# A change to a kernel

A Trainium2 kernel in Tile for eight cores. Each change is traced through the code before it is run; then its result is given, and at the end why.

## The inputs

From the reference program:

~~~python
kernel_name = 'mk_sandwich_d1_jaxref_r4_25b3a3'
~~~

The reference program's inputs, by name, type and shape, before any split over the cores:

~~~text
L0_attn_x: bfloat16 [16, 512, 256]
L0_attn_proj_local: bfloat16 [256, 256]
L0_attn_proj_global: bfloat16 [256, 256]
L0_attn_Wl_in: bfloat16 [768, 256]
L0_attn_bl_in: bfloat16 [768]
L0_attn_Wl_out: bfloat16 [256, 256]
L0_attn_bl_out: bfloat16 [256]
L0_attn_Wg_in: bfloat16 [768, 256]
L0_attn_bg_in: bfloat16 [768]
L0_attn_Wg_out: bfloat16 [256, 256]
L0_attn_bg_out: bfloat16 [256]
L0_attn_fusion_w: bfloat16 [2]
L0_attn_ln_gamma: bfloat16 [256]
L0_attn_ln_beta: bfloat16 [256]
L0_ffn_w_router: bfloat16 [256, 32]
L0_ffn_w_gate: bfloat16 [32, 256, 256]
L0_ffn_w_up: bfloat16 [32, 256, 256]
L0_ffn_w_down: bfloat16 [32, 256, 256]
~~~

## The kernel

This version passes the check below.

~~~python
import numpy as np
import ml_dtypes
import concourse.bass as bass
from concourse import mybir
F32 = mybir.dt.float32
BF = mybir.dt.bfloat16
I32 = mybir.dt.int32
U32 = mybir.dt.uint32
ACT = mybir.ActivationFunctionType
OP = mybir.AluOpType
AX = mybir.AxisListType
GROUPS = [list(range(8))]
CAP = 320
SAFE = 76.0
def input_shard_spec():
    ax = ("core_a", "core_b", "hbm")
    return {
        "L0_ffn_w_gate": (ax, None, None),
        "L0_ffn_w_up": (ax, None, None),
        "L0_ffn_w_down": (ax, None, None),
    }
def kernel(tc, ins, outs):
    nc = tc.nc
    bf = ml_dtypes.bfloat16
    pid = nc.partition_id()
    out = outs[0]
    rr, qq = np.meshgrid(np.arange(128), np.arange(128), indexing="ij")
    cb = np.zeros((128, 1024), np.float32)
    cb[:, 0:128] = np.eye(128)
    cb[:, 128:256] = rr <= qq
    cb[:, 256:384] = rr > qq
    cb[:, 384:512] = rr > qq
    cb[:, 512:640] = np.where(rr > qq, np.e, 1.0)
    cb[:, 640:768] = (rr // 16) == (qq // 16)
    cb[:, 768:896] = np.arange(128)[None]
    cb[:, 896:1024] = qq > rr
    cb_d = nc.inline_tensor(cb.astype(bf), name="c_bf")
    cf = np.zeros((128, 256), np.float32)
    cf[:, 0] = (np.arange(128) % 32 < 16)
    cf[:, 1] = (np.arange(128) % 32 >= 16)
    cf[:, 2] = np.arange(128)
    cf[:, 3] = 1e-5
    cf[:, 8:40] = np.arange(32)[None]
    cf[:, 40:50] = np.arange(10)[None]
    cf[:, 52:56] = 5000.0 - 1.0 + CAP * np.arange(4)[None]
    cf[:, 64:128] = np.arange(64)[None]
    cf[:, 128:160] = -0.5
    cf_d = nc.inline_tensor(cf, name="c_f32")
    pc = np.zeros((8, 128, 32), np.float32)
    for r in range(8):
        pc[r, :, 0:4] = 4 * r + np.arange(4)[None]
        pc[r, :, 16:32] = (np.arange(16) < 2 * r)[None]
    pc_d = nc.inline_tensor(pc, name="c_core")
    rows_d = [nc.dram_tensor(f"rows{w}", [256, 256], BF) for w in range(4)]
    T = nc.dram_tensor("tokens_all", [8192, 256], BF)
    Fl = nc.dram_tensor("f_local", [1280, 256], BF)
    Fa = nc.dram_tensor("f_all", [10240, 256], BF)
    ol = nc.dram_tensor("o_local", [1024, 256], BF)
    oa = nc.dram_tensor("o_all", [8192, 256], BF)
    with (
        tc.tile_pool(name="const", bufs=1) as cp,
        tc.tile_pool(name="work", bufs=2) as wp,
        tc.tile_pool(name="big", bufs=1) as bp,
        tc.tile_pool(name="pt", bufs=5) as ptp,
        tc.tile_pool(name="psS", bufs=2, space=bass.MemoryType.PSUM) as psS,
        tc.tile_pool(name="psO", bufs=2, space=bass.MemoryType.PSUM) as psO,
        tc.tile_pool(name="psM", bufs=2, space=bass.MemoryType.PSUM) as psM,
    ):
        def misc():
            return psM.tile([128, 512], F32, name="misc")
        def miscb(shape):
            return psM.tile(shape, BF, name="misc")
        xs = cp.tile([128, 8, 256], BF, name="xs")
        xv = ins["L0_attn_x"].rearrange("b s d -> (b s) d").rearrange("(w r t p) d -> r p w t d", w=4, r=8, t=2, p=128)
        def load_x(w):
            nc.sync.dma_start(out=xs[:, 2 * w:2 * w + 2, :], in_=xv[bass.ds(pid, 1), :, w].rearrange("a p t d -> (a p) t d"))
        nc.scalar.preload_act_table_set("natural_log_exp_and_others")
        cbt = cp.tile([128, 1024], BF, name="cbt")
        nc.scalar.dma_start(out=cbt[:], in_=cb_d[:, :])
        ident = cbt[:, 0:128]
        incl = cbt[:, 128:256]
        names = ("local", "global")
        proj = [cp.tile([128, 2, 256], BF, name=f"proj{t}") for t in range(2)]
        win = [cp.tile([128, 6, 256], BF, name=f"win{t}") for t in range(2)]
        wout = [cp.tile([128, 2, 256], BF, name=f"wout{t}") for t in range(2)]
        binr = [cp.tile([1, 768], BF, name=f"binr{t}") for t in range(2)]
        bor = [cp.tile([1, 256], BF, name=f"bor{t}") for t in range(2)]
        def load_win(q, t):
            q.dma_start(out=win[t][:], in_=ins[f"L0_attn_W{names[t][0]}_in"].rearrange("(n p) j -> p n j", p=128))
        def load_proj(q, t):
            q.dma_start(out=proj[t][:], in_=ins[f"L0_attn_proj_{names[t]}"].rearrange("(i p) j -> p i j", p=128))
        load_win(nc.sync, 0)
        load_proj(nc.scalar, 0)
        load_x(0)
        load_x(1)
        load_x(2)
        load_x(3)
        cft = cp.tile([128, 256], F32, name="cft")
        nc.gpsimd.dma_start(out=cft[:], in_=cf_d[:, :])
        fw = cp.tile([128, 2], BF, name="fw")
        nc.gpsimd.dma_start(out=fw[:], in_=ins["L0_attn_fusion_w"].rearrange("(o d) -> o d", o=1).to_broadcast([128, 2]))
        for t in range(2):
            nc.scalar.dma_start(out=binr[t][:], in_=ins[f"L0_attn_b{names[t][0]}_in"].rearrange("(o d) -> o d", o=1))
        load_win(nc.sync, 1)
        load_proj(nc.scalar, 1)
        for t in range(2):
            nc.sync.dma_start(out=wout[t][:], in_=ins[f"L0_attn_W{names[t][0]}_out"].rearrange("(n p) j -> p n j", p=128))
            nc.gpsimd.dma_start(out=bor[t][:], in_=ins[f"L0_attn_b{names[t][0]}_out"].rearrange("(o d) -> o d", o=1))
        gam = cp.tile([128, 256], BF, name="gam")
        nc.gpsimd.dma_start(out=gam[:], in_=ins["L0_attn_ln_gamma"].rearrange("(o d) -> o d", o=1).to_broadcast([128, 256]))
        bet = cp.tile([128, 256], BF, name="bet")
        nc.gpsimd.dma_start(out=bet[:], in_=ins["L0_attn_ln_beta"].rearrange("(o d) -> o d", o=1).to_broadcast([128, 256]))
        wr = cp.tile([128, 2, 32], BF, name="wr")
        nc.sync.dma_start(out=wr[:], in_=ins["L0_ffn_w_router"].rearrange("(i p) e -> p i e", p=128))
        pct = cp.tile([128, 32], F32, name="pct")
        nc.sync.dma_start(out=pct[:], in_=pc_d[bass.ds(pid, 1)].rearrange("a p c -> (a p) c"))
        wg = cp.tile([128, 4, 2, 256], BF, name="wg")
        wu = cp.tile([128, 4, 2, 256], BF, name="wu")
        wd = cp.tile([128, 4, 2, 256], BF, name="wd")
        ones = cp.tile([128, 128], BF, name="ones")
        nc.gpsimd.memset(ones[:], 1.0)
        onesf = cp.tile([1, 128], F32, name="onesf")
        nc.vector.memset(onesf[:], 1.0)
        V = [cp.tile([128, 8, 16, 17], BF, name=f"V{t}") for t in range(2)]
        Ve = cp.tile([128, 4, 16, 17], BF, name="Ve")
        for t in range(2):
            nc.gpsimd.memset(V[t][:, :, :, 16:17], 1.0)
        em0 = cp.tile([128, 2], BF, name="em0")
        nc.vector.tensor_copy(out=em0[:], in_=cft[:, 0:2])
        em1 = cp.tile([128, 2], BF, name="em1")
        zw = cp.tile([128, 512], BF, name="zw")
        nc.vector.memset(zw[:], 0.0)
        for _ in range(10):
            ps = psS.tile([128, 2, 512], F32, name="S")
            nc.tensor.matmul(ps[:, 0, :], lhsT=zw[:, 0:128], rhs=zw[:], start=True, stop=True, skip_group_check=True)
        def transp(dst, src, k=128):
            nc.tensor.transpose(dst, src, ident[0:k, 0:k])
        wf = [cp.tile([128, 2, 768], BF, name=f"wf{t}") for t in range(2)]
        wo_t = [cp.tile([128, 2, 256], BF, name=f"wo{t}") for t in range(2)]
        oTt = [cp.tile([128, 2, 256], BF, name=f"woT{t}") for t in range(2)]
        bcol = [cp.tile([128, 6], F32, name=f"bcol{t}") for t in range(2)]
        bvc = [cp.tile([128, 2], BF, name=f"bvc{t}") for t in range(2)]
        gmax = cp.tile([128, 2, 2], F32, name="gmax")
        def fold(ty):
            pT = bp.tile([128, 2, 256], BF, name="pT")
            wT = bp.tile([128, 2, 768], BF, name="wT")
            ps = miscb([128, 2, 2, 128])
            for j in range(2):
                for i in range(2):
                    transp(ps[:, j, i, :], proj[ty][:, i, j * 128:(j + 1) * 128])
            nc.scalar.copy(out=pT[:].rearrange("p j (i d) -> p j i d", i=2), in_=ps[:])
            for j in range(2):
                ps = miscb([128, 6, 128])
                for n in range(6):
                    transp(ps[:, n, :], win[ty][:, n, j * 128:(j + 1) * 128])
                nc.vector.tensor_copy(out=wT[:, j, :].rearrange("p (n d) -> p n d", n=6), in_=ps[:])
            pb = misc()
            for n in range(6):
                nc.tensor.matmul(pb[:, n:n + 1], lhsT=binr[ty][:, n * 128:(n + 1) * 128], rhs=ones[0:1, 0:1], start=True, stop=True, skip_group_check=True)
            nc.vector.tensor_scalar(out=bcol[ty][:, 0:2], in0=pb[:, 0:2], scalar1=0.25, scalar2=None, op0=OP.mult)
            nc.vector.tensor_copy(out=bcol[ty][:, 2:6], in_=pb[:, 2:6])
            for i in range(2):
                psq = misc()
                for j in range(2):
                    nc.tensor.matmul(psq[:, 0:256], lhsT=pT[:, j, i * 128:(i + 1) * 128], rhs=wT[:, j, 0:256], start=(j == 0), stop=(j == 1))
                nc.scalar.mul(wf[ty][:, i, 0:256], psq[:, 0:256], 0.25)
                psk = misc()
                for j in range(2):
                    nc.tensor.matmul(psk[:], lhsT=pT[:, j, i * 128:(i + 1) * 128], rhs=wT[:, j, 256:768], start=(j == 0), stop=(j == 1))
                nc.vector.tensor_copy(out=wf[ty][:, i, 256:768], in_=psk[:])
        def bound(ty):
            bq = wp.tile([1, 256], BF, name="bq")
            nc.vector.tensor_scalar(out=bq[:], in0=binr[ty][:, 0:256], scalar1=0.25, scalar2=None, op0=OP.mult)
            pg = misc()
            for s in range(4):
                sl = slice(s * 128, (s + 1) * 128)
                for i in range(2):
                    nc.tensor.matmul(pg[:, sl], lhsT=wf[ty][:, i, sl], rhs=wf[ty][:, i, sl], start=(i == 0), stop=False, skip_group_check=True)
                br = bq[:, sl] if s < 2 else binr[ty][:, sl]
                nc.tensor.matmul(pg[:, sl], lhsT=br, rhs=br, start=False, stop=True, skip_group_check=True)
            gm = bp.tile([128, 4, 128], F32, name="gm")
            nc.vector.tensor_tensor(out=gm[:], in0=pg[:].rearrange("p (s d) -> p s d", s=4), in1=cbt[:, 640:768].unsqueeze(1).to_broadcast([128, 4, 128]), op=OP.mult)
            g4 = wp.tile([128, 4], F32, name="g4")
            nc.vector.tensor_reduce(out=g4[:], in_=gm[:], axis=AX.X, op=OP.add, apply_absolute_value=True)
            nc.vector.tensor_reduce(out=gmax[:, ty, :], in_=g4[:].rearrange("p (s c) -> p s c", s=2), axis=AX.X, op=OP.max)
        okc = cp.tile([128, 1], F32, name="okc")
        bad_i = cp.tile([1, 1], I32, name="bad_i")
        def bound_flag():
            g2 = wp.tile([128, 2], F32, name="g2")
            nc.vector.tensor_tensor(out=g2[:], in0=gmax[:, 0, :], in1=gmax[:, 1, :], op=OP.max)
            g2b = wp.tile([128, 2], BF, name="g2b")
            nc.vector.tensor_scalar(out=g2b[:], in0=g2[:], scalar1=1.01, scalar2=None, op0=OP.mult)
            pt = miscb([1, 2, 128])
            for s in range(2):
                transp(pt[:, s, :], g2b[:, s:s + 1])
            mq = wp.tile([1, 2], F32, name="mq")
            nc.vector.reduce_max(out=mq[:], in_=pt[:], axis=AX.X)
            pq = wp.tile([1, 2], F32, name="pq2")
            nc.vector.tensor_tensor(out=pq[:, 0:1], in0=mq[:, 0:1], in1=mq[:, 1:2], op=OP.mult)
            nc.vector.tensor_scalar(out=pq[:, 1:2], in0=pq[:, 0:1], scalar1=((SAFE - 1.0) / 257.0) ** 2, scalar2=None, op0=OP.is_le)
            nc.vector.tensor_scalar(out=bad_i[:], in0=pq[:, 1:2], scalar1=-1.0, scalar2=1.0, op0=OP.mult, op1=OP.add)
            po = misc()
            nc.tensor.matmul(po[:, 0:1], lhsT=onesf[:], rhs=pq[:, 1:2], start=True, stop=True)
            nc.vector.tensor_copy(out=okc[:], in_=po[:, 0:1])
            nc.vector.tensor_scalar(out=em1[:], in0=cft[:, 0:2], scalar1=okc[:], scalar2=None, op0=OP.mult)
        fbase = cp.tile([128, 8, 256], BF, name="fbase")
        def out_weights():
            fwf = wp.tile([128, 2], F32, name="fwf")
            fmx = wp.tile([128, 1], F32, name="fmx")
            nc.vector.reduce_max(out=fmx[:], in_=fw[:], axis=AX.X)
            nc.vector.tensor_scalar(out=fwf[:], in0=fw[:], scalar1=fmx[:], scalar2=None, op0=OP.subtract)
            fe = wp.tile([128, 2], F32, name="fe")
            fs = wp.tile([128, 1], F32, name="fs")
            nc.scalar.activation(out=fe[:], in_=fwf[:], func=ACT.Exp)
            nc.vector.reduce_sum(out=fs[:], in_=fe[:], axis=AX.X)
            nc.vector.reciprocal(out=fs[:], in_=fs[:])
            wsm = cp.tile([128, 2], F32, name="wsm")
            nc.vector.tensor_scalar(out=wsm[:], in0=fe[:], scalar1=fs[:], scalar2=None, op0=OP.mult)
            for ty in range(2):
                ps = miscb([128, 2, 2, 128])
                for j in range(2):
                    for n in range(2):
                        transp(ps[:, j, n, :], wout[ty][:, n, j * 128:(j + 1) * 128])
                nc.vector.tensor_scalar(out=oTt[ty][:].rearrange("p j (n d) -> p j n d", n=2), in0=ps[:], scalar1=wsm[:, ty:ty + 1], scalar2=None, op0=OP.mult)
                nc.vector.tensor_scalar(out=wo_t[ty][:], in0=oTt[ty][:], scalar1=okc[:], scalar2=None, op0=OP.mult)
            for ty in range(2):
                nc.vector.tensor_copy(out=bvc[ty][:], in_=bcol[ty][:, 4:6])
            ps = misc()
            for ty in range(2):
                for j in range(2):
                    nc.tensor.matmul(ps[0:1, 0:256], lhsT=bvc[ty][:, j:j + 1], rhs=oTt[ty][:, j, :], start=(ty == 0 and j == 0), stop=(ty == 1 and j == 1))
            b0 = wp.tile([1, 256], F32, name="b0")
            nc.vector.tensor_copy(out=b0[:], in_=ps[0:1, 0:256])
            for ty in range(2):
                nc.vector.scalar_tensor_tensor(out=b0[:], in0=bor[ty][:], scalar=wsm[0:1, ty:ty + 1], in1=b0[:], op0=OP.mult, op1=OP.add)
            brow = wp.tile([1, 256], BF, name="brow")
            nc.vector.tensor_copy(out=brow[:], in_=b0[:])
            ps = misc()
            nc.tensor.matmul(ps[:, 0:256], lhsT=ones[0:1, :], rhs=brow[:], start=True, stop=True)
            b1 = cp.tile([128, 256], BF, name="b1")
            nc.vector.tensor_copy(out=b1[:], in_=ps[:, 0:256])
            nc.gpsimd.tensor_copy(out=fbase[:], in_=b1[:].unsqueeze(1).to_broadcast([128, 8, 256]))
        def rsqrt_of(var_ap, n, nm, eps=1e-5):
            t = wp.tile([128, n], F32, name=nm + "e")
            r = wp.tile([128, n], F32, name=nm + "r")
            nc.scalar.activation(out=t[:], in_=var_ap, func=ACT.Ln, bias=cft[:, 3:4])
            nc.scalar.activation(out=r[:], in_=t[:], func=ACT.Exp, scale=-0.5)
            return r
        def stats2(srcs, nm):
            m = wp.tile([128, len(srcs), 2], F32, name="mv" + nm)
            for k, s in enumerate(srcs):
                st = wp.tile([128, 6], F32, name="st")
                nc.vector.bn_stats(out=st[:], in_=s)
                nc.vector.bn_aggr(out=m[:, k, :], in_=st[:])
            return m, rsqrt_of(m[:, :, 1], len(srcs), nm)
        QE = [cp.tile([128, 2, 2, 1024], BF, name=f"QE{ty}") for ty in range(2)]
        KT = [cp.tile([128, 2, 1024], BF, name=f"KT{ty}") for ty in range(2)]
        xn_t = {}
        def xstat(w):
            m, r = stats2([xs[:, 2 * w + k, :] for k in range(2)], "x")
            xn = cp.tile([128, 2, 256], BF, name=f"xn{w}")
            for k in range(2):
                nc.vector.tensor_scalar(out=xn[:, k, :], in0=xs[:, 2 * w + k, :], scalar1=m[:, k, 0:1], scalar2=r[:, k:k + 1], op0=OP.subtract, op1=OP.mult)
            xn_t[w] = xn
        def xln(w):
            xn = xn_t[w]
            ps = miscb([128, 2, 2, 128])
            for c in range(2):
                for k in range(2):
                    transp(ps[:, c, k, :], xn[:, k, c * 128:(c + 1) * 128])
            xT = wp.tile([128, 2, 256], BF, name="xT")
            nc.vector.tensor_copy(out=xT[:].rearrange("p c (k d) -> p c k d", k=2), in_=ps[:])
            return xT
        def qkv(w, ty, xT):
            ws = slice(w * 256, (w + 1) * 256)
            ps = misc()
            for c in range(2):
                for i in range(2):
                    nc.tensor.matmul(ps[:, c * 256:(c + 1) * 256], lhsT=wf[ty][:, i, c * 128:(c + 1) * 128], rhs=xT[:, i, :], start=(i == 0), stop=(i == 1), skip_group_check=True)
            qb = wp.tile([128, 2, 256], BF, name="qb")
            nc.vector.tensor_tensor(out=qb[:], in0=ps[:].rearrange("p (c d) -> p c d", c=2), in1=bcol[ty][:, 0:2].unsqueeze(2).to_broadcast([128, 2, 256]), op=OP.add)
            em = em0 if w == 0 else em1
            nc.vector.tensor_tensor(out=QE[ty][:, :, :, ws], in0=qb[:].unsqueeze(2).to_broadcast([128, 2, 2, 256]), in1=em[:].unsqueeze(1).unsqueeze(3).to_broadcast([128, 2, 2, 256]), op=OP.mult)
            ps = misc()
            for c in range(2):
                for i in range(2):
                    nc.tensor.matmul(ps[:, c * 256:(c + 1) * 256], lhsT=wf[ty][:, i, 256 + c * 128:256 + (c + 1) * 128], rhs=xT[:, i, :], start=(i == 0), stop=(i == 1), skip_group_check=True)
            for c in range(2):
                nc.scalar.activation(out=KT[ty][:, c, ws], in_=ps[:, c * 256:(c + 1) * 256], func=ACT.Identity, bias=bcol[ty][:, 2 + c:3 + c])
            ps = misc()
            for k in range(2):
                for i in range(2):
                    nc.tensor.matmul(ps[:, k * 256:(k + 1) * 256], lhsT=xT[:, i, k * 128:(k + 1) * 128], rhs=wf[ty][:, i, 512:768], start=(i == 0), stop=(i == 1), skip_group_check=True)
            nc.vector.tensor_copy(out=V[ty][:, 2 * w:2 * w + 2, :, 0:16], in_=ps[:].rearrange("p (k h d) -> p k h d", k=2, h=16))
            if ty == 1:
                nc.vector.tensor_scalar(out=Ve[:, w], in0=V[1][:, 2 * w + 1], scalar1=float(np.e), scalar2=None, op0=OP.mult)
        ON = cp.tile([128, 8, 2, 256], BF, name="ON")
        def normalize(po, t, ty):
            rc = wp.tile([128, 16, 1], F32, name="rc")
            nc.vector.reciprocal(out=rc[:], in_=po[:, :, 16:17])
            nc.vector.tensor_tensor(out=ON[:, t, ty, :].rearrange("p (h d) -> p h d", h=16), in0=po[:, :, 0:16], in1=rc[:].to_broadcast([128, 16, 16]), op=OP.mult)
        def expo(S):
            P = ptp.tile([128, 2, 512], BF, name="P")
            nc.scalar.activation(out=P[:], in_=S[:], func=ACT.Exp)
            return P
        def local_unit(t, a):
            ts_ = slice(t * 128, (t + 1) * 128)
            S = psS.tile([128, 2, 512], F32, name="S")
            for jj in range(2):
                nc.tensor.matmul(S[:, jj, :], lhsT=ident, rhs=cbt[:, 256:384].unsqueeze(1).to_broadcast([128, 4, 128]), start=True, stop=False, skip_group_check=True)
            for c in range(2):
                for jj in range(2):
                    j = 2 * a + jj
                    pr = slice(32 * j, 32 * j + 32)
                    nc.tensor.matmul(S[:, jj, c * 256:(c + 1) * 256], lhsT=KT[0][pr, c, ts_], rhs=QE[0][pr, c, :, ts_], start=False, stop=True, skip_group_check=True)
            P = expo(S)
            return P
        def local_pv(t, a, P, po):
            for jj in range(2):
                for c in range(2):
                    for e in range(2):
                        h = 8 * c + 2 * (2 * a + jj) + e
                        nc.tensor.matmul(po[:, h, :], lhsT=P[:, jj, c * 256 + e * 128:c * 256 + (e + 1) * 128], rhs=V[0][:, t, h, :], start=True, stop=True, skip_group_check=True)
        def global_unit(g, c, a, kt):
            qs = slice(g * 256, (g + 1) * 256)
            ks = slice(g * 256 + kt * 128, g * 256 + (kt + 1) * 128)
            S = psS.tile([128, 2, 512], F32, name="S")
            for jj in range(2):
                j = 2 * a + jj
                pr = slice(32 * j, 32 * j + 32)
                nc.tensor.matmul(S[:, jj, :], lhsT=KT[1][pr, c, ks], rhs=QE[1][pr, c, :, qs], start=True, stop=False, skip_group_check=True)
            for jj in range(2):
                nc.tensor.matmul(S[:, jj, :].rearrange("p (e h q) -> p e h q", e=2, h=2)[:, :, kt, :], lhsT=ident, rhs=cbt[:, 256:512].rearrange("p (e q) -> p e q", e=2), start=False, stop=True, skip_group_check=True)
            return expo(S)
        def global_pv(g, c, a, Ps, pos):
            for hf in range(2):
                for jj in range(2):
                    for e in range(2):
                        h = 8 * c + 2 * (2 * a + jj) + e
                        for kt in range(2):
                            vv = Ve[:, g, h, :] if (hf == 0 and kt == 1) else V[1][:, 2 * g + kt, h, :]
                            nc.tensor.matmul(pos[hf][:, h, :], lhsT=Ps[kt][:, jj, e * 256 + hf * 128:e * 256 + (hf + 1) * 128], rhs=vv, start=(kt == 0), stop=(kt == 1), skip_group_check=True)
        x1a = cp.tile([128, 8, 256], F32, name="x1a")
        ha = cp.tile([128, 8, 256], BF, name="ha")
        gate = cp.tile([128, 8], F32, name="gate")
        idf = cp.tile([128, 8], F32, name="idf")
        idsf = cp.tile([128, 4, 16], F32, name="idsf")
        def post(w):
            t0 = 2 * w
            ps = miscb([128, 2, 4, 128])
            for k in range(2):
                for ty in range(2):
                    for c in range(2):
                        transp(ps[:, k, ty * 2 + c, :], ON[:, t0 + k, ty, c * 128:(c + 1) * 128])
            OT = bp.tile([128, 2, 4, 128], BF, name="OT")
            nc.vector.tensor_copy(out=OT[:], in_=ps[:])
            f = misc()
            for k in range(2):
                fk = f[:, k * 256:(k + 1) * 256]
                for ty in range(2):
                    for c in range(2):
                        nc.tensor.matmul(fk, lhsT=OT[:, k, ty * 2 + c, :], rhs=wo_t[ty][:, c, :], start=(ty == 0 and c == 0), stop=False, skip_group_check=True)
                nc.tensor.matmul(fk, lhsT=ident, rhs=fbase[:, t0 + k, :], start=False, stop=True, skip_group_check=True)
            m, r = stats2([f[:, k * 256:(k + 1) * 256] for k in range(2)], "lnA")
            z = wp.tile([128, 2, 256], BF, name="z")
            for k in range(2):
                nc.vector.tensor_scalar(out=z[:, k, :], in0=f[:, k * 256:(k + 1) * 256], scalar1=m[:, k, 0:1], scalar2=r[:, k:k + 1], op0=OP.subtract, op1=OP.mult)
            z2 = wp.tile([128, 2, 256], BF, name="z2")
            z3 = wp.tile([128, 2, 256], BF, name="z3")
            nc.vector.tensor_tensor(out=z2[:], in0=z[:], in1=gam[:].unsqueeze(1).to_broadcast([128, 2, 256]), op=OP.mult)
            nc.vector.tensor_tensor(out=z3[:], in0=z2[:], in1=bet[:].unsqueeze(1).to_broadcast([128, 2, 256]), op=OP.add)
            m, r = stats2([z3[:, k, :] for k in range(2)], "lnB")
            u = wp.tile([128, 2, 256], F32, name="u")
            for k in range(2):
                nc.vector.tensor_scalar(out=u[:, k, :], in0=z3[:, k, :], scalar1=m[:, k, 0:1], scalar2=r[:, k:k + 1], op0=OP.subtract, op1=OP.mult)
            x1 = x1a[:, t0:t0 + 2, :]
            nc.vector.tensor_tensor(out=x1, in0=u[:], in1=xs[:, t0:t0 + 2, :], op=OP.add)
            m, r = stats2([x1a[:, t0 + k, :] for k in range(2)], "lnC")
            for k in range(2):
                nc.vector.tensor_scalar(out=ha[:, t0 + k, :], in0=x1a[:, t0 + k, :], scalar1=m[:, k, 0:1], scalar2=r[:, k:k + 1], op0=OP.subtract, op1=OP.mult)
            nc.sync.dma_start(out=rows_d[w][:, :].rearrange("(t p) d -> p t d", p=128), in_=ha[:, t0:t0 + 2, :])
            ps = miscb([128, 2, 2, 128])
            for k in range(2):
                for c in range(2):
                    transp(ps[:, k, c, :], ha[:, t0 + k, c * 128:(c + 1) * 128])
            hT = wp.tile([128, 2, 2, 128], BF, name="hTr")
            nc.vector.tensor_copy(out=hT[:], in_=ps[:])
            lg = misc()
            for k in range(2):
                for c in range(2):
                    nc.tensor.matmul(lg[:, k * 32:k * 32 + 32], lhsT=hT[:, k, c, :], rhs=wr[:, c, :], start=(c == 0), stop=(c == 1), skip_group_check=True)
            ls = wp.tile([128, 2, 32], F32, name="ls")
            nc.vector.tensor_copy(out=ls[:], in_=lg[:, 0:64].rearrange("p (k e) -> p k e", k=2))
            mx = wp.tile([128, 2, 8], F32, name="mx")
            mi = wp.tile([128, 2, 8], U32, name="mi")
            for k in range(2):
                nc.vector.max(out=mx[:, k, :], in_=ls[:, k, :])
                nc.vector.max_index(out=mi[:, k, :], in_max=mx[:, k, :], in_values=ls[:, k, :])
            idb = wp.tile([128, 2], BF, name="idb")
            nc.vector.tensor_copy(out=idb[:], in_=mi[:, :, 0])
            pi = miscb([2, 128])
            transp(pi[:], idb[:])
            mine = wp.tile([2, 128], BF, name="mine")
            nc.vector.tensor_copy(out=mine[:], in_=pi[:])
            every = wp.tile([2, 8, 128], BF, name="every")
            src = rows_d[w][:, :].rearrange("a b -> (a b)")
            dst = T[w * 2048:(w + 1) * 2048, :].rearrange("a b -> (a b)")
            with tc.collective(replica_groups=GROUPS, shared_outs=[every[:], dst], sems=2) as cc:
                rv, rv2 = cc.sems
                inc = cc.remote_dma_broadcast_einops(every[:], mine[:], remote_sem=rv, repeat="R p f -> S p R f")
                inc2 = cc.remote_dma_broadcast_einops(dst, src, remote_sem=rv2, repeat="R c -> S (R c)")
                cc.wait_inc(rv, inc, acquire=[every[:]])
                cc.wait_inc(rv2, inc2, acquire=[dst])
            nc.vector.tensor_copy(out=idf[:, t0:t0 + 2], in_=idb[:])
            pe = miscb([128, 8, 2])
            for r8 in range(8):
                transp(pe[:, r8, :], every[:, r8, :], k=2)
            nc.vector.tensor_copy(out=idsf[:, w, :].rearrange("p (r t) -> p r t", r=8), in_=pe[:])
            nm = wp.tile([128, 2], F32, name="nm")
            nc.vector.tensor_scalar(out=nm[:], in0=mx[:, :, 0], scalar1=-1.0, scalar2=None, op0=OP.mult)
            ex = bp.tile([128, 2, 32], F32, name="ex")
            se = wp.tile([128, 2], F32, name="se")
            for k in range(2):
                nc.scalar.activation(out=ex[:, k, :], in_=ls[:, k, :], func=ACT.Exp, bias=nm[:, k:k + 1], accum_out=se[:, k:k + 1])
            nc.vector.reciprocal(out=gate[:, t0:t0 + 2], in_=se[:])
        cum4 = cp.tile([128, 4], F32, name="cum4")
        gacc = cp.tile([128, 2, 10], F32, name="gacc")
        def route_own(w):
            iw = idsf[:, w, :]
            oh = wp.tile([128, 16, 4], BF, name="oh4")
            nc.vector.tensor_tensor(out=oh[:], in0=iw.unsqueeze(2).to_broadcast([128, 16, 4]), in1=pct[:, 0:4].unsqueeze(1).to_broadcast([128, 16, 4]), op=OP.is_equal)
            pp = misc()
            ppv = pp[:, 0:64].rearrange("p (t e) -> p t e", t=16)
            nc.tensor.matmul(ppv, lhsT=incl, rhs=oh[:], start=True, stop=False, skip_group_check=True)
            if w > 0:
                cbf = wp.tile([128, 4], BF, name="cbf")
                nc.vector.tensor_copy(out=cbf[:], in_=cum4[:])
                nc.tensor.matmul(ppv, lhsT=ones[:], rhs=cbf[:].unsqueeze(1).to_broadcast([128, 16, 4]), start=False, stop=False, skip_group_check=True)
            for t in range(15):
                nc.tensor.matmul(ppv[:, t + 1:16, :], lhsT=ones[:], rhs=oh[:, t:t + 1, :].to_broadcast([128, 15 - t, 4]), start=False, stop=(t == 14), skip_group_check=True)
            if w < 3:
                sm = wp.tile([128, 4], F32, name="sm4")
                nc.vector.reduce_sum(out=sm[:], in_=oh[:].rearrange("p t e -> p e t"), axis=AX.X)
                if w == 0:
                    nc.vector.tensor_copy(out=cum4[:], in_=sm[:])
                else:
                    nc.vector.tensor_tensor(out=cum4[:], in0=cum4[:], in1=sm[:], op=OP.add)
            v = wp.tile([128, 16, 4], F32, name="v4")
            nc.vector.scalar_tensor_tensor(out=v[:], in0=ppv, scalar=float(CAP), in1=oh[:], op0=OP.is_le, op1=OP.mult)
            s4 = wp.tile([128, 16, 4], F32, name="s4")
            nc.vector.tensor_tensor(out=s4[:], in0=ppv, in1=cft[:, 52:56].unsqueeze(1).to_broadcast([128, 16, 4]), op=OP.add)
            nc.vector.tensor_tensor(out=s4[:], in0=s4[:], in1=v[:], op=OP.mult)
            zs = wp.tile([128, 16], F32, name="zs")
            nc.vector.reduce_sum(out=zs[:], in_=s4[:], axis=AX.X)
            si = wp.tile([128, 16], I32, name="si")
            nc.vector.tensor_scalar(out=si[:], in0=zs[:], scalar1=-5000.0, scalar2=None, op0=OP.add)
            hi = wp.tile([128, 16], I32, name="hi")
            nc.vector.tensor_scalar(out=hi[:], in0=si[:], scalar1=7, scalar2=None, op0=OP.arith_shift_right)
            lo = wp.tile([128, 16], I32, name="lo")
            nc.vector.tensor_scalar(out=lo[:], in0=si[:], scalar1=127, scalar2=None, op0=OP.bitwise_and)
            lof = wp.tile([128, 16], F32, name="lof")
            nc.vector.tensor_copy(out=lof[:], in_=lo[:])
            hif = wp.tile([128, 16], F32, name="hif")
            nc.vector.tensor_copy(out=hif[:], in_=hi[:])
            m1 = bp.tile([128, 16, 10], F32, name="m1")
            nc.vector.tensor_tensor(out=m1[:], in0=hif[:].unsqueeze(2).to_broadcast([128, 16, 10]), in1=cft[:, 40:50].unsqueeze(1).to_broadcast([128, 16, 10]), op=OP.is_equal)
            VV = bp.tile([128, 16, 2, 10], BF, name="VV")
            nc.vector.tensor_tensor(out=VV[:, :, 0, :], in0=m1[:], in1=cft[:, 64 + 16 * w:80 + 16 * w].unsqueeze(2).to_broadcast([128, 16, 10]), op=OP.mult)
            nc.vector.tensor_scalar(out=VV[:, :, 1, :], in0=m1[:], scalar1=cft[:, 2:3], scalar2=None, op0=OP.mult)
            A = bp.tile([128, 16, 128], BF, name="A")
            for t in range(16):
                nc.vector.tensor_scalar(out=A[:, t, :], in0=cbt[:, 768:896], scalar1=lof[:, t:t + 1], scalar2=None, op0=OP.is_equal)
            pM = misc()
            pMv = pM[:, 0:20].rearrange("p (a b) -> p a b", a=2)
            for t in range(16):
                nc.tensor.matmul(pMv, lhsT=A[:, t, :], rhs=VV[:, t, :, :], start=(t == 0), stop=(t == 15), skip_group_check=True)
            if w == 0:
                nc.vector.tensor_copy(out=gacc[:], in_=pMv)
            else:
                nc.vector.tensor_tensor(out=gacc[:], in0=gacc[:], in1=pMv, op=OP.add)
        cum = cp.tile([128, 32], F32, name="cum")
        sidx = cp.tile([128, 8], I32, name="sidx")
        def route_home(w):
            iw = idsf[:, w, :]
            oh = bp.tile([128, 16, 32], BF, name="ohh")
            nc.vector.tensor_tensor(out=oh[:], in0=iw.unsqueeze(2).to_broadcast([128, 16, 32]), in1=cft[:, 8:40].unsqueeze(1).to_broadcast([128, 16, 32]), op=OP.is_equal)
            om = bp.tile([128, 16, 32], BF, name="om")
            nc.vector.tensor_tensor(out=om[:], in0=oh[:], in1=pct[:, 16:32].unsqueeze(2).to_broadcast([128, 16, 32]), op=OP.mult)
            pre = wp.tile([128, 32], F32, name="pre")
            nc.vector.reduce_sum(out=pre[:], in_=om[:].rearrange("p t e -> p e t"), axis=AX.X)
            if w > 0:
                nc.vector.tensor_tensor(out=pre[:], in0=pre[:], in1=cum[:], op=OP.add)
            preb = wp.tile([128, 32], BF, name="preb")
            nc.vector.tensor_copy(out=preb[:], in_=pre[:])
            if w < 3:
                sm = wp.tile([128, 32], F32, name="sm")
                nc.vector.reduce_sum(out=sm[:], in_=oh[:].rearrange("p t e -> p e t"), axis=AX.X)
                if w == 0:
                    nc.vector.tensor_copy(out=cum[:], in_=sm[:])
                else:
                    nc.vector.tensor_tensor(out=cum[:], in0=cum[:], in1=sm[:], op=OP.add)
            io = idf[:, 2 * w:2 * w + 2]
            oho = wp.tile([128, 2, 32], BF, name="oho")
            nc.vector.tensor_tensor(out=oho[:], in0=io.unsqueeze(2).to_broadcast([128, 2, 32]), in1=cft[:, 8:40].unsqueeze(1).to_broadcast([128, 2, 32]), op=OP.is_equal)
            pp = misc()
            ppv = pp[:, 0:64].rearrange("p (t e) -> p t e", t=2)
            nc.tensor.matmul(ppv, lhsT=incl, rhs=oho[:], start=True, stop=False, skip_group_check=True)
            nc.tensor.matmul(ppv, lhsT=ones[:], rhs=preb[:].unsqueeze(1).to_broadcast([128, 2, 32]), start=False, stop=False, skip_group_check=True)
            nc.tensor.matmul(ppv[:, 1, :], lhsT=ones[:], rhs=oho[:, 0, :], start=False, stop=True, skip_group_check=True)
            pr = bp.tile([128, 2, 32], F32, name="pr")
            nc.vector.tensor_tensor(out=pr[:], in0=ppv, in1=oho[:], op=OP.mult)
            po = wp.tile([128, 2], F32, name="posv")
            nc.vector.reduce_sum(out=po[:], in_=pr[:], axis=AX.X)
            ii = wp.tile([128, 2], I32, name="ii")
            nc.vector.tensor_copy(out=ii[:], in_=io)
            i3 = wp.tile([128, 2], I32, name="i3")
            nc.vector.tensor_scalar(out=i3[:], in0=ii[:], scalar1=3, scalar2=None, op0=OP.bitwise_and)
            i4 = wp.tile([128, 2], I32, name="i4")
            nc.vector.tensor_scalar(out=i4[:], in0=ii[:], scalar1=2, scalar2=None, op0=OP.arith_shift_right)
            f3 = wp.tile([128, 2], F32, name="f3")
            nc.vector.tensor_scalar(out=f3[:], in0=i3[:], scalar1=8.0 * CAP, scalar2=-1.0, op0=OP.mult, op1=OP.add)
            f4 = wp.tile([128, 2], F32, name="f4")
            nc.vector.scalar_tensor_tensor(out=f4[:], in0=i4[:], scalar=float(CAP), in1=f3[:], op0=OP.mult, op1=OP.add)
            nc.vector.tensor_tensor(out=f4[:], in0=f4[:], in1=po[:], op=OP.add)
            rej = wp.tile([128, 2], F32, name="rej")
            nc.vector.tensor_scalar(out=rej[:], in0=po[:], scalar1=float(CAP), scalar2=100000.0, op0=OP.is_gt, op1=OP.mult)
            nc.vector.tensor_tensor(out=sidx[:, 2 * w:2 * w + 2], in0=f4[:], in1=rej[:], op=OP.add)
        fold(0)
        xstat(0)
        xT = xln(0)
        qkv(0, 0, xT)
        fold(1)
        qkv(0, 1, xT)
        for w in range(1, 4):
            xstat(w)
        yg = cp.tile([128, 8, 256], BF, name="yg")
        for w in range(4):
            units = [("l", 2 * w, 0), ("l", 2 * w, 1), ("l", 2 * w + 1, 0), ("l", 2 * w + 1, 1)]
            units += [("g", c, a, kt) for c in range(2) for a in range(2) for kt in range(2)]
            pend = []
            st = {}
            def flush():
                u, P = pend.pop(0)
                if u[0] == "l":
                    if u[2] == 0:
                        st["po"] = psO.tile([128, 16, 17], F32, name="po")
                    local_pv(u[1], u[2], P, st["po"])
                    if u[2] == 1:
                        normalize(st["po"], u[1], 0)
                else:
                    _, c, a, kt = u
                    if kt == 0:
                        st["P0"] = P
                        return
                    if c == 0 and a == 0:
                        st["pos"] = [psO.tile([128, 16, 17], F32, name="po") for _ in range(2)]
                    global_pv(w, c, a, [st["P0"], P], st["pos"])
                    if c == 1 and a == 1:
                        for hf in range(2):
                            normalize(st["pos"][hf], 2 * w + hf, 1)
            nxt = None
            for k, u in enumerate(units):
                P = local_unit(u[1], u[2]) if u[0] == "l" else global_unit(w, *u[1:])
                pend.append((u, P))
                if len(pend) > 2:
                    flush()
                if w == 0 and k == 1:
                    bound(0)
                    bound(1)
                    bound_flag()
                    out_weights()
                    for t, n in ((wg, "gate"), (wu, "up"), (wd, "down")):
                        nc.sync.dma_start(out=t[:], in_=ins[f"L0_ffn_w_{n}"].rearrange("e (i p) f -> p e i f", p=128))
                    nc.gpsimd.memset(yg[:], 0.0)
                if k == 2 and w > 0:
                    post(w - 1)
                if k == 5 and w < 3:
                    nxt = xln(w + 1)
                    qkv(w + 1, 0, nxt)
                if k == 7 and w < 3:
                    qkv(w + 1, 1, nxt)
                if k == 8 and w > 0:
                    route_own(w - 1)
            while pend:
                flush()
        post(3)
        route_own(3)
        gi = cp.tile([128, 10], F32, name="gi")
        gidx = cp.tile([128, 10], I32, name="gidx")
        nc.vector.scalar_tensor_tensor(out=gi[:], in0=gacc[:, 0, :], scalar=128.0, in1=gacc[:, 1, :], op0=OP.mult, op1=OP.add)
        nc.vector.tensor_copy(out=gidx[:], in_=gi[:])
        G = cp.tile([128, 10, 256], BF, name="G")
        hTe = cp.tile([128, 2, 1280], BF, name="hTe")
        aT = cp.tile([128, 2, 1280], BF, name="aT")
        ye = cp.tile([128, 4, 3, 256], BF, name="ye")
        def gather(b):
            nc.gpsimd.indirect_dma_start(out=G[:, b, :], out_offset=None, in_=T[:, :], in_offset=bass.IndirectOffsetOnAxis(ap=gidx[:, b:b + 1], axis=0))
            ps = miscb([128, 2, 128])
            for c in range(2):
                transp(ps[:, c, :], G[:, b, c * 128:(c + 1) * 128])
            nc.vector.tensor_copy(out=hTe[:, :, b * 128:(b + 1) * 128], in_=ps[:])
        def ffn(e):
            es = slice(e * CAP, (e + 1) * CAP)
            for f in range(2):
                S = psS.tile([128, 2, 512], F32, name="S")
                for k, wt in enumerate((wg, wu)):
                    for c in range(2):
                        nc.tensor.matmul(S[:, k, 0:CAP], lhsT=wt[:, e, c, f * 128:(f + 1) * 128], rhs=hTe[:, c, es], start=(c == 0), stop=(c == 1), skip_group_check=True)
                sg = wp.tile([128, CAP], BF, name="sg")
                nc.scalar.activation(out=sg[:], in_=S[:, 0, 0:CAP], func=ACT.Silu)
                nc.vector.tensor_tensor(out=aT[:, f, es], in0=sg[:], in1=S[:, 1, 0:CAP], op=OP.mult)
            for j in range(3):
                n = min(128, CAP - j * 128)
                py = psO.tile([128, 256], F32, name="po")
                for f in range(2):
                    nc.tensor.matmul(py[0:n, :], lhsT=aT[:, f, e * CAP + j * 128:e * CAP + j * 128 + n], rhs=wd[:, e, f, :], start=(f == 0), stop=(f == 1), skip_group_check=True)
                nc.scalar.copy(out=ye[0:n, e, j, :], in_=py[0:n, :])
            fe = Fl[e * CAP:(e + 1) * CAP, :]
            nc.sync.dma_start(out=fe[0:256, :].rearrange("(j p) d -> p j d", p=128), in_=ye[:, e, 0:2, :])
            nc.sync.dma_start(out=fe[256:320, :], in_=ye[0:64, e, 2, :])
            src = fe.rearrange("a b -> (a b)")
            dst = Fa[e * 8 * CAP:(e + 1) * 8 * CAP, :].rearrange("a b -> (a b)")
            with tc.collective(replica_groups=GROUPS, shared_outs=[dst], sems=1) as cc:
                (rv,) = cc.sems
                inc = cc.remote_dma_broadcast_einops(dst, src, remote_sem=rv, repeat="R c -> S (R c)")
                cc.wait_inc(rv, inc, acquire=[dst])
        done = 0
        for e in range(4):
            need = -(-(e + 1) * CAP // 128)
            while done < need:
                gather(done)
                done += 1
            ffn(e)
        for w in range(4):
            route_home(w)
        ob = cp.tile([128, 8, 256], BF, name="ob")
        for t in range(8):
            nc.gpsimd.indirect_dma_start(out=yg[:, t, :], out_offset=None, in_=Fa[:, :], in_offset=bass.IndirectOffsetOnAxis(ap=sidx[:, t:t + 1], axis=0), bounds_check=10239, oob_is_err=False)
            h2 = wp.tile([128, 256], F32, name="h2")
            nc.vector.scalar_tensor_tensor(out=h2[:], in0=yg[:, t, :], scalar=gate[:, t:t + 1], in1=ha[:, t, :], op0=OP.mult, op1=OP.add)
            m, r = stats2([h2[:]], "lnE")
            o2 = wp.tile([128, 256], F32, name="o2")
            nc.vector.tensor_scalar(out=o2[:], in0=h2[:], scalar1=m[:, 0, 0:1], scalar2=r[:], op0=OP.subtract, op1=OP.mult)
            nc.vector.tensor_tensor(out=ob[:, t, :], in0=o2[:], in1=x1a[:, t, :], op=OP.add)
        outv = out.rearrange("b s d -> (b s) d").rearrange("(w r q) d -> w r (q d)", w=4, r=8)
        for w in range(4):
            nc.sync.dma_start(out=ol[w * 256:(w + 1) * 256, :].rearrange("(t p) d -> p t d", p=128), in_=ob[:, 2 * w:2 * w + 2, :])
            src = ol[w * 256:(w + 1) * 256, :].rearrange("a b -> (a b)")
            dst = oa[w * 2048:(w + 1) * 2048, :].rearrange("a b -> (a b)")
            with tc.collective(replica_groups=GROUPS, shared_outs=[dst], sems=1) as cc:
                (rv,) = cc.sems
                inc = cc.remote_dma_broadcast_einops(dst, src, remote_sem=rv, repeat="R c -> S (R c)")
                cc.wait_inc(rv, inc, acquire=[dst])
            nc.sync.dma_start(out=outv[w], in_=oa[w * 2048:(w + 1) * 2048, :].rearrange("(r q) d -> r (q d)", r=8))
~~~

## The check

Each version is built for the chip and then run in the instruction-level simulator with its race detector on. The run must end, and the outputs must be finite and agree with the reference within bounds. A version can fail by a data race, a semaphore race, a deadlock, NaN or inf, wrong values, a read of memory that it has not written, or a refusal by the build. The simulator fills memory that was never written with NaN and refuses most reads of bytes that still belong to an earlier tile. Tile gives a tile its slot at its first write; tiles of one tag take their slots in the order in which the code first writes them, while other ready work may be reordered; a deadlock over slots is found when the kernel is built.

## Change 1, to the kernel above

~~~diff
--- before.py
+++ after.py
@@ -64,10 +64,13 @@
         tc.tile_pool(name="pt", bufs=5) as ptp,
         tc.tile_pool(name="psS", bufs=2, space=bass.MemoryType.PSUM) as psS,
         tc.tile_pool(name="psO", bufs=2, space=bass.MemoryType.PSUM) as psO,
-        tc.tile_pool(name="psM", bufs=2, space=bass.MemoryType.PSUM) as psM,
+        tc.tile_pool(name="psM", bufs=1, space=bass.MemoryType.PSUM) as psM,
+        tc.tile_pool(name="psQ", bufs=1, space=bass.MemoryType.PSUM) as psQ,
     ):
         def misc():
             return psM.tile([128, 512], F32, name="misc")
+        def miscq():
+            return psQ.tile([128, 512], F32, name="miscq")
         def miscb(shape):
             return psM.tile(shape, BF, name="misc")
         xs = cp.tile([128, 8, 256], BF, name="xs")
@@ -144,30 +147,32 @@
         def fold(ty):
             pT = bp.tile([128, 2, 256], BF, name="pT")
             wT = bp.tile([128, 2, 768], BF, name="wT")
-            ps = miscb([128, 2, 2, 128])
+            ps = psQ.tile([128, 2, 2, 128], BF, name="miscq")
             for j in range(2):
                 for i in range(2):
                     transp(ps[:, j, i, :], proj[ty][:, i, j * 128:(j + 1) * 128])
             nc.scalar.copy(out=pT[:].rearrange("p j (i d) -> p j i d", i=2), in_=ps[:])
+            ps = psS.tile([128, 2, 8, 128], BF, name="S")
             for j in range(2):
-                ps = miscb([128, 6, 128])
                 for n in range(6):
-                    transp(ps[:, n, :], win[ty][:, n, j * 128:(j + 1) * 128])
-                nc.vector.tensor_copy(out=wT[:, j, :].rearrange("p (n d) -> p n d", n=6), in_=ps[:])
+                    transp(ps[:, j, n, :], win[ty][:, n, j * 128:(j + 1) * 128])
+                if j == 0:
+                    nc.vector.tensor_copy(out=wT[:, j, :].rearrange("p (n d) -> p n d", n=6), in_=ps[:, j, 0:6, :])
+                else:
+                    nc.scalar.copy(out=wT[:, j, :].rearrange("p (n d) -> p n d", n=6), in_=ps[:, j, 0:6, :])
             pb = misc()
             for n in range(6):
                 nc.tensor.matmul(pb[:, n:n + 1], lhsT=binr[ty][:, n * 128:(n + 1) * 128], rhs=ones[0:1, 0:1], start=True, stop=True, skip_group_check=True)
             nc.vector.tensor_scalar(out=bcol[ty][:, 0:2], in0=pb[:, 0:2], scalar1=0.25, scalar2=None, op0=OP.mult)
             nc.vector.tensor_copy(out=bcol[ty][:, 2:6], in_=pb[:, 2:6])
             for i in range(2):
-                psq = misc()
+                S = psS.tile([128, 2, 512], F32, name="S")
                 for j in range(2):
-                    nc.tensor.matmul(psq[:, 0:256], lhsT=pT[:, j, i * 128:(i + 1) * 128], rhs=wT[:, j, 0:256], start=(j == 0), stop=(j == 1))
-                nc.scalar.mul(wf[ty][:, i, 0:256], psq[:, 0:256], 0.25)
-                psk = misc()
+                    nc.tensor.matmul(S[:, 0, 0:256], lhsT=pT[:, j, i * 128:(i + 1) * 128], rhs=wT[:, j, 0:256], start=(j == 0), stop=(j == 1))
+                nc.scalar.mul(wf[ty][:, i, 0:256], S[:, 0, 0:256], 0.25)
                 for j in range(2):
-                    nc.tensor.matmul(psk[:], lhsT=pT[:, j, i * 128:(i + 1) * 128], rhs=wT[:, j, 256:768], start=(j == 0), stop=(j == 1))
-                nc.vector.tensor_copy(out=wf[ty][:, i, 256:768], in_=psk[:])
+                    nc.tensor.matmul(S[:, 1, :], lhsT=pT[:, j, i * 128:(i + 1) * 128], rhs=wT[:, j, 256:768], start=(j == 0), stop=(j == 1))
+                nc.vector.tensor_copy(out=wf[ty][:, i, 256:768], in_=S[:, 1, :])
         def bound(ty):
             bq = wp.tile([1, 256], BF, name="bq")
             nc.vector.tensor_scalar(out=bq[:], in0=binr[ty][:, 0:256], scalar1=0.25, scalar2=None, op0=OP.mult)
@@ -264,7 +269,7 @@
             xn_t[w] = xn
         def xln(w):
             xn = xn_t[w]
-            ps = miscb([128, 2, 2, 128])
+            ps = psQ.tile([128, 2, 2, 128], BF, name="miscq")
             for c in range(2):
                 for k in range(2):
                     transp(ps[:, c, k, :], xn[:, k, c * 128:(c + 1) * 128])
@@ -273,7 +278,7 @@
             return xT
         def qkv(w, ty, xT):
             ws = slice(w * 256, (w + 1) * 256)
-            ps = misc()
+            ps = miscq()
             for c in range(2):
                 for i in range(2):
                     nc.tensor.matmul(ps[:, c * 256:(c + 1) * 256], lhsT=wf[ty][:, i, c * 128:(c + 1) * 128], rhs=xT[:, i, :], start=(i == 0), stop=(i == 1), skip_group_check=True)
@@ -281,13 +286,13 @@
             nc.vector.tensor_tensor(out=qb[:], in0=ps[:].rearrange("p (c d) -> p c d", c=2), in1=bcol[ty][:, 0:2].unsqueeze(2).to_broadcast([128, 2, 256]), op=OP.add)
             em = em0 if w == 0 else em1
             nc.vector.tensor_tensor(out=QE[ty][:, :, :, ws], in0=qb[:].unsqueeze(2).to_broadcast([128, 2, 2, 256]), in1=em[:].unsqueeze(1).unsqueeze(3).to_broadcast([128, 2, 2, 256]), op=OP.mult)
-            ps = misc()
+            ps = miscq()
             for c in range(2):
                 for i in range(2):
                     nc.tensor.matmul(ps[:, c * 256:(c + 1) * 256], lhsT=wf[ty][:, i, 256 + c * 128:256 + (c + 1) * 128], rhs=xT[:, i, :], start=(i == 0), stop=(i == 1), skip_group_check=True)
             for c in range(2):
                 nc.scalar.activation(out=KT[ty][:, c, ws], in_=ps[:, c * 256:(c + 1) * 256], func=ACT.Identity, bias=bcol[ty][:, 2 + c:3 + c])
-            ps = misc()
+            ps = miscq()
             for k in range(2):
                 for i in range(2):
                     nc.tensor.matmul(ps[:, k * 256:(k + 1) * 256], lhsT=xT[:, i, k * 128:(k + 1) * 128], rhs=wf[ty][:, i, 512:768], start=(i == 0), stop=(i == 1), skip_group_check=True)
@@ -564,7 +569,12 @@
                 pend.append((u, P))
                 if len(pend) > 2:
                     flush()
-                if w == 0 and k == 1:
+                if k == 2 and w > 0:
+                    post(w - 1)
+                if k == 5 and w < 3:
+                    nxt = xln(w + 1)
+                    qkv(w + 1, 0, nxt)
+                if w == 0 and k == 6:
                     bound(0)
                     bound(1)
                     bound_flag()
@@ -572,11 +582,6 @@
                     for t, n in ((wg, "gate"), (wu, "up"), (wd, "down")):
                         nc.sync.dma_start(out=t[:], in_=ins[f"L0_ffn_w_{n}"].rearrange("e (i p) f -> p e i f", p=128))
                     nc.gpsimd.memset(yg[:], 0.0)
-                if k == 2 and w > 0:
-                    post(w - 1)
-                if k == 5 and w < 3:
-                    nxt = xln(w + 1)
-                    qkv(w + 1, 0, nxt)
                 if k == 7 and w < 3:
                     qkv(w + 1, 1, nxt)
                 if k == 8 and w > 0:
~~~

### Trace

1. The hunks in order.
 - Pools: `psM` goes from `bufs=2` to `bufs=1`; a new pool `psQ` with `bufs=1` and a helper `miscq()` appear.
 - `fold`: the `proj` transposes go to tag `miscq`; the `win` transposes go into one `psS` tile `[128, 2, 8, 128]` BF of tag `S`, evacuated by Vector for j=0 and by Scalar for j=1; the q products go into `S[:, 0, 0:256]` and the k and v products into `S[:, 1, :]`.
 - `xln`: its PSUM tile takes tag `miscq`.
 - `qkv`: all three PSUM tiles come from `miscq()`.
 - Main loop: `post(w - 1)` at k=2 and `xln`/`qkv(w + 1, 0, nxt)` at k=5 now stand before the bound block, and the bound block's condition moves from `k == 1` to `k == 6`.
 - The old copies of the `post` and `qkv` lines are removed. Touched there: `em1`, `okc`, `bad_i`, `wo_t`, `fbase`, `wg`, `wu`, `wd`, `yg`.

2. PSUM space. `psS`: a tile is 2*512*4 = 4096 B, two banks, times 2 bufs = 4 banks. `psO`: 16*17*4 = 1088 B, padded to one bank, times 2 = 2. `psM` = 1 and `psQ` = 1. The total is 8, and the Trainium skill's PSUM page gives 8 banks of 2 KiB per partition. It fits exactly.

3. Shape of the new tag `S` tile. `[128, 2, 8, 128]` BF is 2*8*128*2 = 4096 B, the same as the F32 tile. `ps[:, j, n, :]` starts at j*2048 + n*256, so j=0 lies in the first bank and j=1 in the second. The reads `ps[:, j, 0:6, :]` cover the six slices written in that trip; slices 6 and 7 are never written and never read. Output dtype equals input dtype for the transposes, as before. That closes.

4. Does the Scalar copy of j=1 meet the Vector copy of j=0 in one bank? Vector reads the first bank and Scalar the second, and TensorE's j=1 transposes write the second. Different banks may be used together, and Tile orders a same-bank pair of two engines within one tile in any case. No conflict.

5. Accumulation groups in `fold`. `S[:, 0, 0:256]` gets `start=(j == 0)`, then its stop at j=1; only then does `S[:, 1, :]` start, in the other bank. A start clears bits only in its own bank, so neither group disturbs the other. The read of `S[:, 1, :]` covers 512 columns, all written by `rhs=wT[:, j, 256:768]`.

6. Can one `psM` slot deadlock? The question is whether any code needs two `misc` tiles live at once. In `fold`, `pb` is read by two Vector instructions and nothing else. In `bound`, `pg` ends at `gm`. In `bound_flag`, `pt` ends at `reduce_max`, then `po` begins. In `post`, `ps` ends at `OT`, then `f` is written; `f` ends at `z`; then `ps`, `lg`, `pi`, `pe` each end at their copy. In `route_own`, `pp` is last read by the first `s4` line, before `pM` begins. `route_home` and `gather` hold one each. Each tile's readers need nothing from a later tile, so the chain moves.

7. The `psQ` chain: `fold(0)` `ps`, `xln(0)`, three of `qkv`, `fold(1)` `ps`, three of `qkv`, then `xln(1)` and so on. Each is evacuated before the next first write: q into `qb`, k into `KT` by Scalar, v into `V`. One slot is enough here too. The `psS` chain in `fold` uses three tiles over two slots, each drained by its own copies. No cycle shows.

8. The moved block in the main loop. Its outputs are listed with their readers. `wo_t`, `fbase`: read in `post`, first called at w=1, k=2, after w=0, k=6. `wg`, `wu`, `wd`: read in `ffn`, much later. `yg`: read at the end. `okc`: read in `bound_flag` and `out_weights`, both inside the block. `em1` remains.

9. `em1`: its only write is in `bound_flag`: `nc.vector.tensor_scalar(out=em1[:], in0=cft[:, 0:2], scalar1=okc[:], ...)`. Its only reader is in `qkv`: `em = em0 if w == 0 else em1`, used as `in1=em[:]...` for the write of `QE[ty][:, :, :, ws]`. Is the first read after the write?

10. Trips by hand for w=0. Before the loop: `qkv(0, 0, xT)` and `qkv(0, 1, xT)` have parameter w=0 and take `em0`. k=0 to 4: units and flushes, with no bound block, since its condition is now `k == 6`. k=5: `nxt = xln(1)`, `qkv(1, 0, nxt)`; the parameter is 1, so `em = em1`. At this point in the trace `em1` has no write at all. k=6: `bound_flag()` writes `em1`. k=7: `qkv(1, 1, nxt)` reads it, correctly.

11. Could reordering save it? Tile derives dependencies from the order in which the code accesses the tile. The k=5 read precedes the write, so the later write depends on the read as write-after-read, and the read has no producer. The tile gets its slot only at a first write, which in traced order comes after this read. In the old version the block at k=1 stood ahead of k=5 and gave the read its producer. `em1` is declared in pool `const` with no memset or copy, unlike `em0`, which is filled by `tensor_copy`. No other line fills those bytes.

12. Consequence. The `QE[0]` window 1 multiply reads `em1` bytes never written: four bytes per partition. In the simulator these hold NaN or belong to no valid tile contents. Were the read let through, `QE[0][:, :, :, 256:512]` would be NaN and window 1's local scores with it.

13. Weighing. Space, banks, groups and slot chains close in steps 2 to 7. The read of `em1` at w=0, k=5 ahead of its only write is certain on every schedule. It is met first as a read of unwritten memory; NaN further on would be only a result of it. The forecast is failure by a read of memory never written, with a refusal by the build or NaN as the less likely faces of the same fault.

Verdict before the run: it reads memory that it has not written, or goes out of bounds (chance of passing: 3 in 100).

### Result

The version read memory that it had not written, or went out of bounds.

~~~text
concourse.bass_interp.WorkerFailure: Worker process crashed during simulation: 1 (exit code 1), 2 (exit code 1), 3 (exit code 1), 4 (exit code 1), 5 (exit code 1), 6 (exit code 1), 7 (exit code 1), 8 (exit code 1)
Worker 1 raised RuntimeError: Attempt to read data for sbuf tensor em1_179 (id: 33) accessed memory that's uninitialized
(The other workers' errors are in this exception's `raised`, and on stderr.)
~~~

## Trying a fix

Steps 9 to 11 found it: the message's `em1` (tensor `em1_179`, id 33, worker 1) is read by `qkv(1, 0, nxt)` at w=0, k=5, while `bound_flag()` first writes it at `k == 6`. The repair must write it by k=4; moving the whole block keeps its internal order.

~~~diff
--- before.py
+++ after.py
@@ -575,5 +575,5 @@
                     nxt = xln(w + 1)
                     qkv(w + 1, 0, nxt)
-                if w == 0 and k == 6:
+                if w == 0 and k == 4:
                     bound(0)
                     bound(1)
~~~

At k=4 `bound_flag()` writes `em1` one trip before its first reader, and every other output of the block still precedes its readers. The block's `misc` tiles are live one at a time, while `qkv` uses `miscq`, so the single slots form no cycle. PSUM stays at 8 banks. What remains is a second fault hidden by the early stop, in the single-slot pools or the new tag `S` tile; the trace closes those points, so passing is likely. Chance of passing: 93 in 100.

The patched version passed the check.

The run confirms that the block at `k == 4` gives `em1` its producer before the first read, and that the rest passes in the simulator; it was not run on a chip. The patch cures the fault. It gives up two trips of the block's move, k=6 to k=4. The text before the run says that `em1` must be written by k=4; that holds only while the block stands below the k=5 call, and a write at k=5 ahead of `qkv(w + 1, 0, nxt)` would serve as well. Another place to mend is the `bound` and `bound_flag` calls alone, ahead of that call, with `out_weights` left at k=6. No hunk was tested alone.

## Why change 1 failed

The rule that decides the case: memory must be written before it is read, which comes from the stated check, and Tile takes a read's producer from the order of the code, so a later write cannot supply it. Before the change the block at `k == 1` stood ahead of the k=5 call and protected the read.

A chip would be harmed too, by the code: the window 1 `QE[0]` values would be multiplied by whatever bytes lay there (not run).

The trace in hindsight. The forecast was right, and by the real cause. Steps 9 and 10 decided it, and both hold. Recounted: PSUM banks 4 + 2 + 1 + 1 = 8; the `S` tile is 4096 bytes in both forms; `em1` holds 2 BF elements, 4 bytes per partition. Step 6 did not list the `misc` tiles of `out_weights`; each of those is drained before the next as well. The patched version keeps the single `psM` and `psQ` slots, so the doubts of steps 2, 6 and 7 are settled for the build and the simulator only.

To carry over. When a block of setup calls is moved later in an unrolled loop, list every tile the block writes and find each one's first reader by loop trip, including readers picked by a conditional such as `em = em0 if w == 0 else em1`.
